# A change to a kernel

A Trainium2 kernel in raw Bass. Each change is traced through the code before it is run; then its result is given, and at the end why.

## The inputs

From the reference program:

~~~python
kernel_name = 'mk_adj_preln_d2_adj_r2_984c3d'
~~~

The reference program's inputs, by name, type and shape:

~~~text
x: float32 [32, 256, 128]
adj: float32 [256, 256]
L0_gnn_W1: float32 [256, 128]
L0_gnn_b1: float32 [256]
L0_gnn_g1: float32 [256]
L0_gnn_be1: float32 [256]
L0_gnn_W2: float32 [128, 256]
L0_gnn_b2: float32 [128]
L0_gnn_g2: float32 [128]
L0_gnn_be2: float32 [128]
L1_gnn_Wg0: float32 [128, 128]
L1_gnn_bg0: float32 [128]
L1_gnn_Wg1: float32 [128, 128]
L1_gnn_bg1: float32 [128]
L1_gnn_Wih: float32 [4, 512, 128]
L1_gnn_Whh: float32 [4, 512, 128]
L1_gnn_bih: float32 [4, 512]
L1_gnn_bhh: float32 [4, 512]
~~~

## The kernel

This version passes the check below. Parts that the changes do not touch are left out, as marked.

~~~python
import concourse.bass as bass
from concourse import mybir
from contextlib import ExitStack
F32 = mybir.dt.float32
F32R = mybir.dt.float32r
ALU = mybir.AluOpType
ACT = mybir.ActivationFunctionType
AX = mybir.AxisListType
P = 128
KIB = 1024
def gnn_lstm_kernel(nc, x, adj, W1, b1, g1, be1, W2, b2, g2, be2,
                    Wg0, bg0, Wg1, bg1, Wih, Whh, bih, bhh, out):
    B, N, D = x.shape
    TT = N // P
    HH = W1.shape[0] // P
    GB = 4
    NG = B // GB
    GC = GB * N
    BANK = 512
    CHUNKS = NG // 2
    CB = 2 * GB
    SKIP = Wih.shape[0]
# ... lines 23 to 25 left out
    R_B1, R_G1, R_BE1 = 0, HH, 2 * HH
# ... lines 27 to 29 left out
    R_BG = R_BHH + SKIP * GATES
    ROWS = R_BG + 2
    ctx = ExitStack()
    with ctx:
# ... lines 34 to 39 left out
        def at(name, shape, dt, offset):
            return nc.alloc_sbuf_tensor_at(name, shape, dt, offset=base + offset)
        NMAT = 2 * SKIP - 1
        SLOTS = 4
        AT_X, AT_Z, AT_Z2, AT_WL, AT_Y, AT_S, AT_R, AT_SMALL = (
            k * KIB for k in (0, 32, 96, 128, 156, 164, 180, 196))
        x_row = at("x_row", [P, B, TT, D], F32, AT_X)
        z1 = at("z1", [P, HH, NG, GC], F32, AT_Z)
        h_hi = at("h_hi", [P, CHUNKS, CB * N], F32R, AT_Z)
        h_lo = at("h_lo", [P, CHUNKS, CB * N], F32R, AT_Z + 32 * KIB)
        z2 = at("z2", [P, NG, GC], F32, AT_Z2)
        agg_hi = at("agg_hi", [P, 2, GC], F32R, AT_Z2)
        agg_lo = at("agg_lo", [P, 2, GC], F32R, AT_Z2 + 8 * KIB)
        ones = at("ones", [P, P], F32, AT_Z2 + 16 * KIB)
        ahat_hi = at("ahat_hi", [P, TT, N], F32R, AT_Z2 + 20 * KIB)
        ahat_lo = at("ahat_lo", [P, TT, N], F32R, AT_Z2 + 26 * KIB)
        raw_2 = at("raw_2", [P, HH * P], F32, AT_Z2 + 28 * KIB)
        raw_g = at("raw_g", [P, 2, D], F32, AT_Z2 + 29 * KIB)
        raw_v = at("raw_v", [ROWS, D], F32, AT_Z2 + 31 * KIB)
        normed2 = at("normed2", [P, 2, TT, GB, D], F32, AT_Z2)
        w1_hi = at("w1_hi", [P, HH, P], F32R, AT_Z2 + 22 * KIB)
        w1_lo = at("w1_lo", [P, HH, P], F32R, AT_Z2 + 23 * KIB)
        adj_t = at("adj_t", [P, TT, N], F32, AT_Z2 + 24 * KIB)
        mid_hi = at("mid_hi", [P, CHUNKS, BANK], F32R, AT_Z2)
        mid_lo = at("mid_lo", [P, CHUNKS, BANK], F32R, AT_Z2 + 8 * KIB)
        cell = at("cell", [P, CHUNKS, BANK], F32, AT_Z2 + 16 * KIB)
        sum_even = at("sum_even", [P, P, CB], F32, AT_Z2 + 24 * KIB)
        sum_odd = [at(f"sum_odd{k}", [P, P, CB], F32, offset)
                   for k, offset in enumerate((AT_Z2 + 28 * KIB, AT_R + 8 * KIB, AT_R + 12 * KIB))]
        wl_hi = at("wl_hi", [P, NMAT, GATES, P], F32R, AT_WL)
        wl_lo = at("wl_lo", [P, NMAT, GATES, P], F32R, AT_WL + NMAT * 2 * KIB)
        normed = at("normed", [P, 2, TT, GB, D], F32, AT_Y)
        y_col = at("y_col", [P, 2, GC], F32, AT_Y)
        s_hi = at("s_hi", [P, 2, GC], F32R, AT_S)
        s_lo = at("s_lo", [P, 2, GC], F32R, AT_S + 8 * KIB)
        r_t = at("r_t", [P, 2, GC], F32, AT_R)
        g_hi = at("g_hi", [P, 2, GC], F32R, AT_Z2 + 8 * KIB)
        g_lo = at("g_lo", [P, 2, GC], F32R, AT_R + 8 * KIB)
# ... lines 78 to 83 stand in the diff
        raw_1 = at("raw_1", [P, HH, D], F32, AT_Z + 52 * KIB)
        ahat_t = at("ahat_t", [P, TT, N], F32, AT_Z + 54 * KIB)
        lnst1 = at("lnst1", [P, CHUNKS, 2 * RG, 6], F32, AT_Z + 60 * KIB)
        lnt1 = at("lnt1", [P, CHUNKS, 6, 2 * RG], F32, AT_Z + 62 * KIB)
        w1_t = at("w1_t", [P, HH, P], F32, AT_Z + 56 * KIB)
        s_t = at("s_t", [P, 2, GC], F32, AT_S)
        adj_f = at("adj_f", [P, TT, N], F32, AT_S + 12 * KIB)
        agg_t = at("agg_t", [P, 2, GC], F32, AT_Z2)
        raw_l = at("raw_l", [P, NMAT, GATES, D], F32, AT_R)
        small = {"at": AT_SMALL}
        def sb(name, shape, dt=F32):
            t = at(name, shape, dt, small["at"])
            small["at"] += -(-row_bytes(shape) // 32) * 32
            return t
        ident = sb("ident", [P, P])
        ident_r = sb("ident_r", [P, P], F32R)
        adj_hi = sb("adj_hi", [P, TT, N], F32R)
        adj_lo = sb("adj_lo", [P, TT, N], F32R)
        wg_hi = sb("wg_hi", [P, P], F32R)
        wg_lo = sb("wg_lo", [P, P], F32R)
        wg_1 = sb("wg_1", [P, P])
        bias_rows = sb("bias_rows", [P, 2, N])
        vec = sb("vec", [P, ROWS])
        lbias = sb("lbias", [P, SKIP * GATES])
        mv = sb("mv", [P, 3, 2])
        sc_a = sb("sc_a", [P, 3])
        sh_a = sb("sh_a", [P, 3])
        deg = sb("deg", [P, 5, TT])
        bnt = sb("bnt", [P, 4, HH])
# ... lines 113 to 116 left out
        rstd1 = sb("rstd1", [P, CHUNKS, 2 * RG])
        shift1 = sb("shift1", [P, CHUNKS, 2 * RG])
        rstd = sb("rstd", [P, 2, RG])
        shift = sb("shift", [P, 2, RG])
        ps = ctx.enter_context(nc.psum_tensor("ps", [P, 8, BANK], F32))
        def both(first):
            return ps[:, first:first + 2, :].rearrange("p a c -> p (a c)")
        def sem(name):
            return ctx.enter_context(nc.semaphore(name))
        ld_adj, ld_w1, ld_w, ld_vec, ld_lstm = (sem(n) for n in ("ld_adj", "ld_w1", "ld_w", "ld_vec", "ld_lstm"))
        EARLY = 3
        LOADS = [(0, GB // 2), (GB // 2, GB // 2), (GB, GB)] + [(c * CB, CB) for c in range(1, CHUNKS)]
        ld_x = [sem(f"ld_x{n}") for n in range(len(LOADS))]
        BATCHES = [(g * GB, GB) for g in range(EARLY, 4)] + [(c * CB, CB) for c in range(2, CHUNKS)]
        FIRST_STATS = 2 * EARLY + len(BATCHES)
        FIRST_TILES = NG + EARLY
        FIRST_TAILS = NG - EARLY
        const_ready = sem("const_ready")
        adj_ps, adj_sb = sem("adj_ps"), sem("adj_sb")
        sums_ps = sem("sums_ps")
        scaled, ahat_ps = sem("scaled"), sem("ahat_ps")
        ahat_head, ahat_ready = sem("ahat_head"), sem("ahat_ready")
        w1_ps, w1_head, w1_ready = sem("w1_ps"), sem("w1_head"), sem("w1_ready")
        vec_ps, w2_ps, w2_sb = sem("vec_ps"), sem("w2_ps"), sem("w2_sb")
        early_ps, early_sb = sem("early_ps"), sem("early_sb")
        w1_whole, ahat_whole = sem("w1_whole"), sem("ahat_whole")
        rs_ps = sem("rs_ps")
        rs_read = sem("rs_read")
        whole_bank = sem("whole_bank")
        seeded_1, seeded_2 = sem("seeded_1"), sem("seeded_2")
        ident_ready = sem("ident_ready")
        wl_ps, wl_head, wl_done = sem("wl_ps"), sem("wl_head"), sem("wl_done")
        step = sem("step")
        pstep = sem("pstep")
        var_ready, root_ready = sem("var_ready"), sem("root_ready")
        st_ready, stat_ready = sem("st_ready"), sem("stat_ready")
# ... lines 153 to 158 stand in the diff
        y_ready, y_ps, x1_ready = sem("y_ready"), sem("y_ps"), sem("x1_ready")
        n_ready, n_head, n_tail = sem("n_ready"), sem("n_head"), sem("n_tail")
        agg2_ps, agg2_head, agg2_tail = (sem(n) for n in ("agg2_ps", "agg2_head", "agg2_tail"))
        r_ps, r_sb = sem("r_ps"), sem("r_sb")
        u_ps, u_head, u_tail = sem("u_ps"), sem("u_head"), sem("u_tail")
        h_ps, h_head, h_tail = sem("h_ps"), sem("h_head"), sem("h_tail")
        gates_ps = sem("gates_ps")
        gates_sb = sem("gates_sb")
        c_ready, tc_ready, h_done = sem("c_ready"), sem("tc_ready"), sem("h_done")
        even_ready, odd_ready = sem("even_ready"), sem("odd_ready")
        out_ps, row_ready = sem("out_ps"), sem("row_ready")
        out_done = sem("out_done")
        ACT_TILES = RG // 4
        def whole(g):
            return 2 * g + 2 if g < 2 else g + 3
        LSTM_BANK = {4: 3, 5: 0, 6: 1}
        HB = GB // 2
        def half_rows(v, h):
# ... lines 177 to 179 left out
        def batch_rows(first, graphs):
            return slice(first % CB // GB * RG, (first % CB + graphs) // GB * RG)
        def half_of_group(v, h):
            return half_tiles(v.rearrange("p (t b d) -> p t b d", t=TT, b=GB), h)
        STEPS = []
        for w in range(1, SKIP + 1):
            windows = N // w
            parts = -(-windows * CB // BANK)
            for part in range(parts):
                first, end = (-(-windows * k // parts) for k in (part, part + 1))
                for s in range(w):
                    STEPS.append((w, s, first, end - first))
# ... lines 192 to 216 left out
        UNIT, PIECE, ROW_BANK = {}, {}, {}
# ... lines 218 to 246 left out
        def cell_of(c, n):
            w, s, first, count = STEPS[n]
# ... lines 249 to 262 left out
        def _(sp):
            def load_x(n):
                first, graphs = LOADS[n]
                sp.dma_start(x_row[:, first:first + graphs, :, :],
                             x[first:first + graphs, :, :].rearrange("b (p t) d -> p b t d", t=TT)).then_inc(ld_x[n], 16)
# ... lines 268 to 273 left out
            sp.dma_start(raw_2[:, :], W2).then_inc(ld_w, 16)
# ... lines 275 to 280 left out
            for row, v in ((R_B1, b1), (R_G1, g1), (R_BE1, be1)):
                sp.dma_start(raw_v[row:row + HH, :], v.rearrange("(k p) -> k p", p=P)).then_inc(ld_vec, 16)
            for row, v in ((R_B2, b2), (R_G2, g2), (R_BE2, be2)):
                sp.dma_start(raw_v[row:row + 1, :], v.rearrange("(k p) -> k p", p=P)).then_inc(ld_vec, 16)
            for row, v in ((R_BG, bg0), (R_BG + 1, bg1)):
                sp.dma_start(raw_v[row:row + 1, :], v.rearrange("(k p) -> k p", p=P)).then_inc(ld_vec, 16)
            for row, v in ((R_BIH, bih), (R_BHH, bhh)):
                sp.dma_start(raw_v[row:row + SKIP * GATES, :], v.rearrange("w (q p) -> (w q) p", p=P)).then_inc(ld_vec, 16)
# ... lines 289 to 295 left out
        def _(pool):
            pool.memset(ident[:, :], 0.0).then_inc(const_ready, 1)
# ... lines 298 to 300 left out
            pool.memset(ones[:, :], 1.0).then_inc(const_ready, 1)
# ... lines 302 to 304 left out
            def link(instruction):
                links["value"] = links["value"] + 1
                instruction.then_inc(pstep, 1)
                pool.wait_ge(pstep, links["value"])
# ... lines 309 to 311 left out
            def layernorm_stats(n, stats, temps, rstd_, shift_, tiles):
# ... lines 313 to 327 left out
                pool.tensor_scalar(rstd_, half_r, 2.0, None, ALU.mult).then_inc(stat_ready, 1)
# ... lines 329 to 341 left out
            for g in range(EARLY):
                c, k = divmod(g, 2)
                rows = slice(k * RG, (k + 1) * RG)
                for h in range(2):
# ... lines 346 to 350 left out
                    pool.tensor_tensor(shift_, less_mean, root_, ALU.mult).then_inc(stat_ready, 1)
# ... lines 352 to 359 left out
            for n, (first, graphs) in enumerate(BATCHES):
                c, rows = first // CB, batch_rows(first, graphs)
                half_r, v4, less_mean2 = (lnt1[:, c, t, rows] for t in (2, 4, 5))
                pool.wait_ge(st_ready, 2 * EARLY + n + 1)
                link(pool.tensor_tensor(half_r, v4, powers[:, 0:v4.shape[-1]], ALU.pow))
                pool.tensor_tensor(shift1[:, c, rows], less_mean2, half_r, ALU.mult)
                pool.tensor_scalar(rstd1[:, c, rows], half_r, 2.0, None, ALU.mult).then_inc(stat_ready, 1)
                pool.wait_ge(stat_ready, 2 * EARLY + n + 1)
# ... lines 368 to 372 left out
            for g, h in ((g, h) for g in range(2) for h in range(2)):
# ... lines 374 to 377 left out
                pool.tensor_tensor(shift_, less_mean, root_, ALU.mult).then_inc(stat_ready, 1)
# ... lines 379 to 391 left out
        def _(pe):
# ... lines 393 to 415 left out
            def early_product(g):
                for c in range(2):
                    cols = slice(c * BANK, (c + 1) * BANK)
                    pe.wait_ge(early_sb, 2 * g + c + 1)
                    for hh in range(HH):
                        if g:
                            pe.wait_ge(z1_sb, 2 * (g - 1) + hh + 1)
# ... lines 423 to 426 left out
            def weights_1(g, hh, c):
                cols = slice(c * BANK, (c + 1) * BANK)
                return three(ps[:, 4 + 2 * hh + c, :], w1_hi[:, hh, :], w1_lo[:, hh, :],
                             agg_hi[:, g % 2, cols], agg_lo[:, g % 2, cols], True, True)
            def aggregate_1(g):
                pe.wait_ge(n_tail, g - EARLY + 1)
                if g - 2 < EARLY:
                    pe.wait_ge(early_sb, 2 * (g - 2) + 2)
                else:
                    pe.wait_ge(agg_tail, g - 2 - EARLY + 1)
                aggregate(g % 2, ahat_hi, ahat_lo, agg_ps)
            def first_product(g):
                pe.wait_ge(agg_tail, g - EARLY + 1)
                for hh in range(HH):
                    pe.wait_ge(z1_sb, 2 * (g - 1) + hh + 1)
                    for c in range(2):
                        last = weights_1(g, hh, c)
                    last.then_inc(z1_ps, 1)
            pe.wait_ge(const_ready, 3)
            pe.wait_ge(ld_adj, 16)
            for t in range(TT):
                for n in range(TT):
                    last = pe.matmul(ps[:, 7, t:t + 1], raw_a[:, n, t:N:TT], ones[:, 0:1], start=n == 0, stop=n == TT - 1)
            last.then_inc(sums_ps, 1)
            for m in range(TT):
                for n in range(TT):
                    last = pe.transpose(ps[:, 0, m * N + n * P:m * N + (n + 1) * P],
                                        raw_a[:, n, m:N:TT], ident[:, :])
            last.then_inc(adj_ps, 1)
            pe.wait_ge(scaled, 1)
            for m in range(TT):
                for n in range(TT):
                    last = pe.transpose(ps[:, 4 + m, n * P:(n + 1) * P],
                                        a_norm[:, n, m:N:TT], ident[:, :])
                last.then_inc(ahat_ps, 1)
            pe.wait_ge(ld_w1, 16)
            for k in range(HH):
                last = pe.transpose(ps[:, 6, k * P:(k + 1) * P], raw_1[:, k, :], ident[:, :])
            last.then_inc(w1_ps, 1)
            pe.wait_ge(ahat_whole, TT)
            pe.wait_ge(adj_sb, 1)
            early_aggregate(0)
            pe.wait_ge(w1_whole, 1)
            for g in range(1, EARLY):
                early_product(g - 1)
                early_aggregate(g)
            pe.wait_ge(ahat_ready, 1)
            pe.wait_ge(w1_ready, 1)
            aggregate_1(EARLY)
            early_product(EARLY - 1)
# ... lines 477 to 524 stand in the diff
                        last = pe.transpose(ps[:, bank + t, b * D:(b + 1) * D],
                                            y_col[:, k, b * N + t:(b + 1) * N:TT], ident[:, :])
                last.then_inc(y_ps, 1)
            for k, h in ((k, h) for k in range(2) for h in range(2)):
                pe.wait_ge(y_ready, 2 * k + h + 1)
                if (k, h) == (1, 1):
                    pe.wait_ge(wl_done, 5)
                for t in range(TT):
                    for b in range(HB):
                        first = (h * HB + b) * N + t
                        last = pe.transpose(ps[:, (4, 2)[k] + h, (t * HB + b) * D:(t * HB + b + 1) * D],
                                            y_col[:, k, first:first + N - t:TT], ident[:, :])
                last.then_inc(y_ps, 1)
            def first_aggregate(k, h):
                pe.wait_ge(n_act, FIRST_TILES + 2 * k + h + 1)
                pe.wait_ge(n_head, FIRST_TILES + 2 * k + h + 1)
                for b in range(h * HB, (h + 1) * HB):
                    for m in range(TT):
                        rows = slice((m * GB + b) * D, (m * GB + b + 1) * D)
                        last = pe.matmul(ps[:, 2 * k + h, (b % 2) * N:(b % 2 + 1) * N], s_t[:, k, rows], adj_f[:, m, :],
                                         start=m == 0 and b % 2 == 0, stop=m == TT - 1, skip_group_check=True)
# ... lines 546 to 557 left out
            def first_weights(i, k):
                pe.wait_ge(seeded_1, 2 * i + k + 1)
                for c in range(2):
                    pe.wait_ge(agg2_tail, 2 * (2 * i + k) + c + 1)
                    dst = ps[:, 4 + 2 * k + c, :]
                    cols = slice(c * BANK, (c + 1) * BANK)
                    three(dst, wg_hi[:, :], wg_lo[:, :], g_hi[:, k, cols], g_lo[:, k, cols],
                          False, True).then_inc(r_ps, 1)
            def second_weights(i, k, rows_of):
                if rows_of:
                    pe.wait_ge(x1_ready, whole(rows_of))
                for n in range(GB * TT):
                    if n % 4 == 0:
                        pe.wait_ge(r_sb, 2 * (2 * i + k) + n // 4 + 1)
                    cols = slice(n // TT * N + n % TT, (n // TT + 1) * N, TT)
# ... lines 573 to 576 left out
            def second_aggregate(i, k, graphs=range(GB)):
                pe.wait_ge(seeded_2, 2 * i + k + 1)
                for b in graphs:
                    if b % 2 == 0:
                        pe.wait_ge(u_tail, 2 * (2 * i + k) + b // 2 + 1)
                    for m in range(TT):
                        cols = slice(b * N + m * P, b * N + (m + 1) * P)
# ... lines 584 to 611 left out
            pe.wait_ge(z2_sb, 2 + NG)
# ... lines 613 to 617 left out
            pe.wait_ge(wl_done, NMAT)
# ... lines 619 to 639 left out
            def last_unit():
                c, n = final_unit
                w, s, first, count = STEPS[n]
# ... lines 643 to 657 left out
            def unit(c, n, within):
                w, s, first, count = STEPS[n]
                u = UNIT[c, n]
                cols = count * CB
                x_hi, x_lo = (seq(t, c, w, s, first, count) for t in (h_hi, h_lo))
                if w == 1:
                    pe.wait_ge(h_tail, 2 + (2 * c + 2 if u < 2 else NG))
                    if u == 1:
                        pe.wait_ge(h_tail, 2 + NG - 1)
# ... lines 667 to 716 left out
        def _(act):
            def normalise(dst, n, i, k, rstd_, shift_, tiles):
                for m in range(RG - tiles, RG):
                    t, b = divmod(m, GB)
                    last = act.activation(dst[:, k, t, b, :], x_row[:, i * CB + (k * GB + b), t, :], ACT.Identity,
                                          bias=shift_[:, m:m + 1], scale=rstd_[:, m:m + 1])
# ... lines 723 to 728 left out
            def rows_head(src, n, k):
                act.wait_ge(n_ready, n + 1)
                act.activation(s_hi[:, k, :], src[:, k, :, :, :].rearrange("p t b d -> p (t b d)"),
                               ACT.Relu).then_inc(n_head, 1)
            def early_rows(g, h):
# ... lines 734 to 738 left out
                for b in range(h * HB, (h + 1) * HB):
                    m = k * RG + GB + b
                    last = act.activation(normed[:, k, 1, b, :], x_row[:, g * GB + b, 1, :], ACT.Identity,
                                          bias=shift1[:, c, m:m + 1], scale=rstd1[:, c, m:m + 1])
                last.then_inc(n_act, 1)
            def early_rows_out(g, h):
# ... lines 745 to 749 left out
                act.activation(half_of_group(s_t[:, k, :], h), half_tiles(normed[:, k, :, :, :], h),
                               ACT.Relu).then_inc(n_head, 1)
            def early_aggregate_out(g, h):
                cols = slice(h * BANK, (h + 1) * BANK)
                act.wait_ge(early_ps, 2 * g + h + 1)
                act.activation(agg_t[:, g % 2, cols], ps[:, 2 * (g % 2) + h, :], ACT.Copy).then_inc(early_sb, 1)
            def aggregate_head(g):
                act.wait_ge(agg_ps, g - EARLY + 1)
                act.activation(agg_hi[:, g % 2, :], both(2 * (g % 2)), ACT.Copy).then_inc(agg_head, 1)
            def hidden(g):
                for hh in range(HH):
                    act.wait_ge(z1_ps, 2 * g + hh + 1)
                    act.activation(z1[:, hh, g, :], both(4 + 2 * hh), ACT.Copy).then_inc(z1_sb, 1)
            def next_rows_1(g):
                c, k = divmod(g, 2)
                batch = [n for n, (first, graphs) in enumerate(BATCHES) if first <= g * GB < first + graphs][0]
                act.wait_ge(stat_ready, 2 * EARLY + batch + 1)
                if g - 2 < EARLY:
                    act.wait_ge(n_head, 2 * (g - 2) + 2)
                else:
                    act.wait_ge(n_tail, g - 2 - EARLY + 1)
                rows = slice(k * RG, (k + 1) * RG)
                normalise(normed, EARLY + g, c, k, rstd1[:, c, rows], shift1[:, c, rows], ACT_TILES)
                if g - 2 < EARLY:
                    act.wait_ge(early_ps, 2 * (g - 2) + 2)
                else:
                    act.wait_ge(agg_ps, g - 2 - EARLY + 1)
                rows_head(normed, EARLY + g, k)
            act.wait_ge(adj_ps, 1)
            for m in range(TT):
                last = act.activation(adj_t[:, m, :].rearrange("p (j s) -> p s j", s=TT),
                                      ps[:, 0, m * N:(m + 1) * N].rearrange("p (s j) -> p s j", s=TT), ACT.Copy)
# ... lines 782 to 784 left out
            act.activation(ahat_t[:, 0, :].rearrange("p (j s) -> p s j", s=TT),
                           ps[:, 4, 0:N].rearrange("p (s j) -> p s j", s=TT), ACT.Identity,
                           scale=dinv[:, 0:1]).then_inc(ahat_whole, 1)
# ... lines 788 to 791 left out
            act.activation(w1_t[:, :, :].rearrange("p k c -> p (k c)"), ps[:, 6, 0:HH * P], ACT.Copy).then_inc(w1_whole, 1)
# ... lines 793 to 799 left out
            act.activation(w1_hi[:, :, :], w1_t[:, :, :], ACT.Copy).then_inc(w1_head, 1)
            act.wait_ge(ahat_whole, TT)
            act.activation(ahat_hi[:, :, :], ahat_t[:, :, :], ACT.Copy).then_inc(ahat_head, 1)
            for g in range(2, EARLY):
                hidden(g - 2)
                for h in range(2):
                    early_rows(g, h)
                    early_aggregate_out(g - 1, h)
                    early_rows_out(g, h)
            hidden(EARLY - 2)
            next_rows_1(EARLY)
            for h in range(2):
                early_aggregate_out(EARLY - 1, h)
            next_rows_1(EARLY + 1)
            for g in range(EARLY, NG):
                aggregate_head(g)
                if g == EARLY:
                    hidden(g - 1)
                if g + 2 < NG:
# ... lines 819 to 835 stand in the diff
            act.wait_ge(bn2_ready, 1)
            def batchnormed(i, k):
                act.wait_ge(y_ps, whole(2 * i + k - 2))
                if 2 * i + k == NG - 1:
                    act.wait_ge(z2_sb, 2 + NG)
                act.activation(y_col[:, k, :], z2[:, 2 * i + k, :], ACT.Identity,
                               bias=sh_a[:, 2:3], scale=sc_a[:, 2:3]).then_inc(y_ready, 1)
            def tanh_c(c, n):
                w, s, first, count = STEPS[n]
                u, cols = UNIT[c, n], count * CB
                act.wait_ge(c_ready, u + 1)
                act.activation(gate[:, u % SLOTS, 2, 0:cols], cell_of(c, n), ACT.Tanh).then_inc(tc_ready, 1)
            def last_gates_in(before):
                c, n = final_unit
                u, w = UNIT[c, n], STEPS[n][0]
                act.wait_ge(h_done, u - SLOTS + 1)
                g_ = gate[:, u % SLOTS, :, :]
                def taken(f, half):
                    act.wait_ge(gates_ps, gate_half_at(f, half))
                    col = (w - 1) * GATES + f
                    act.activation(g_[:, f, columns(half)], ps[:, half_bank(f, half), 0:BANK // 2],
                                   ACT.Tanh if f == 2 else ACT.Sigmoid,
                                   bias=lbias[:, col:col + 1]).then_inc(gates_sb, 1)
# ... lines 859 to 873 left out
            def gates_in(c, n, before):
                w, s, first, count = STEPS[n]
                cols, u = count * CB, UNIT[c, n]
                if u >= SLOTS:
                    act.wait_ge(h_done, u - SLOTS + 1)
                for f in gates_of(n):
                    act.wait_ge(gates_ps, GATE_AT[u, f])
                    col = (w - 1) * GATES + f
                    act.activation(gate[:, u % SLOTS, f, 0:cols], ps[:, bank_of(u, f), 0:cols],
                                   ACT.Tanh if f == 2 else ACT.Sigmoid,
                                   bias=lbias[:, col:col + 1]).then_inc(gates_sb, 1)
                    if f == 2 and before:
                        tanh_c(*before)
            def aggregated_head(i, k):
                act.wait_ge(agg2_ps, whole(2 * i + k))
                for c in range(2):
                    act.activation(g_hi[:, k, c * BANK:(c + 1) * BANK], ps[:, 2 * k + c, :], ACT.Copy).then_inc(agg2_head, 1)
            def first_aggregated_head(k, c):
                act.wait_ge(agg2_ps, 2 * k + c + 1)
                act.activation(g_hi[:, k, c * BANK:(c + 1) * BANK], ps[:, 2 * k + c, :], ACT.Copy).then_inc(agg2_head, 1)
            def first_weights_out(i, k):
                for c in range(2):
                    act.wait_ge(r_ps, 2 * (2 * i + k) + c + 1)
                    act.activation(r_t[:, k, c * BANK:(c + 1) * BANK], ps[:, 4 + 2 * k + c, :], ACT.Relu).then_inc(r_sb, 1)
            def seed(layer, k, done):
                act.activation(both(4 + 2 * k).rearrange("p (b t) -> p b t", b=GB),
                               bias_rows[:, layer, :].unsqueeze(1).broadcast_to((P, GB, N)), ACT.Copy).then_inc(done, 1)
# ... lines 901 to 909 left out
            def second_weights_head(i, k):
                for c in range(2):
                    act.wait_ge(u_ps, 2 * (2 * i + k) + c + 1)
                    act.activation(g_hi[:, k, c * BANK:(c + 1) * BANK], ps[:, 2 * k + c, :], ACT.Copy).then_inc(u_head, 1)
            def layers_head(i, k):
                act.wait_ge(h_ps, 2 * i + k + 1)
                act.activation(of_group(h_hi, i, k), by_node(4 + 2 * k), ACT.Relu).then_inc(h_head, 1)
# ... lines 917 to 947 left out
            def first_batchnormed(k, h):
                cols = slice(h * BANK, (h + 1) * BANK)
                act.activation(y_col[:, k, cols], z2[:, k, cols], ACT.Identity,
                               bias=sh_a[:, 2:3], scale=sc_a[:, 2:3]).then_inc(y_ready, 1)
            def first_rows(k, h):
# ... lines 953 to 955 left out
                for b in range(h * HB, (h + 1) * HB):
                    m = GB + b
                    last = act.activation(tiles[:, 1, b, :], x_row[:, k * GB + b, 1, :], ACT.Relu,
                                          bias=shift[:, k, m:m + 1], scale=rstd[:, k, m:m + 1])
                last.then_inc(n_act, 1)
                act.wait_ge(n_ready, FIRST_TILES + n + 1)
                act.activation(tiles[:, 0, h * HB:(h + 1) * HB, :], normed2[:, k, 0, h * HB:(h + 1) * HB, :],
                               ACT.Relu).then_inc(n_head, 1)
# ... lines 964 to 967 left out
            act.activation(z2[:, NG - 1, :], both(6), ACT.Copy).then_inc(z2_sb, 1)
# ... lines 969 to 998 left out
            for i in range(1, CHUNKS):
                graph_layers(i, i + 1 < CHUNKS, i + 3 < CHUNKS)
# ... lines 1001 to 1011 left out
        def _(dve):
            for s in (z2_sb, h_tail):
                dve.sem_inc(s, 2)
            links = {"value": 0}
            def link(instruction):
                links["value"] = links["value"] + 1
                instruction.then_inc(step, 1)
                dve.wait_ge(step, links["value"])
            def split(head, tail, src):
                link(dve.tensor_copy(head, src))
                return dve.tensor_tensor(tail, src, head.bitcast(F32), ALU.subtract)
            def rows_tail(src, n, k):
                dve.wait_ge(n_head, n + 1)
                dve.scalar_tensor_tensor(out=s_lo[:, k, :], in0=src[:, k, :, :, :].rearrange("p t b d -> p (t b d)"),
                                         scalar=0.0, in1=s_hi[:, k, :].bitcast(F32), op0=ALU.max,
                                         op1=ALU.subtract).then_inc(n_tail, 1)
            def row_stats(i, k):
                for t in range(TT):
                    for b in range(GB):
                        last = dve.bn_stats(lnst[:, k, t * GB + b, :], x_row[:, i * CB + (k * GB + b), t, :])
                last.then_inc(st_ready, 1)
            def batchnorm_affine(n, stats, first, width, rows, done):
                for k, s in enumerate(stats):
                    last = dve.bn_aggr(mv[:, first + k, :], s)
                link(last)
                mean, var = mv[:, first:first + width, 0], mv[:, first:first + width, 1]
# ... lines 1038 to 1049 stand in the diff
                    dve.scalar_tensor_tensor(out=shift_, in0=d, scalar=scale, in1=beta, op0=ALU.mult,
                                             op1=ALU.add).then_inc(done, 1)
                else:
                    link(dve.tensor_tensor(d, d, scale, ALU.mult))
                    dve.tensor_tensor(shift_, d, beta, ALU.add).then_inc(done, 1)
            def row_tiles(g, graphs):
                ready = [n for n, (first, count) in enumerate(LOADS) if first <= g * GB + graphs[0] < first + count][0]
                dve.wait_ge(ld_x[ready], 16)
                c, k = divmod(g, 2)
                for b in graphs:
                    for t in range(TT):
                        last = dve.bn_stats(lnst1[:, c, k * RG + t * GB + b, :], x_row[:, g * GB + b, t, :])
                return last
            def early_stats(g, h):
                link(row_tiles(g, range(h * HB, (h + 1) * HB)))
            def early_affine(g, h):
                c, k = divmod(g, 2)
                rows = slice(k * RG, (k + 1) * RG)
                for t in range(TT):
                    for b in range(h * HB, (h + 1) * HB):
                        last = dve.bn_aggr(first_mv[:, t * GB + b, :], lnst1[:, c, k * RG + t * GB + b, :])
                link(last)
                mean, var = (half_rows(first_mv[:, :, v], h) for v in range(2))
                dve.tensor_scalar(half_rows(lnt1[:, c, 5, rows], h), mean, -1.0, None, ALU.mult)
# ... lines 1074 to 1080 left out
            def batch_stats(n):
                first, graphs = BATCHES[n]
                for g in range(first // GB, (first + graphs) // GB):
                    last = row_tiles(g, range(GB))
                link(last)
                c, rows = first // CB, batch_rows(first, graphs)
# ... lines 1087 to 1091 left out
                link(dve.tensor_tensor(both_, stats[:, :, 2], stats[:, :, 5], ALU.add))
                dve.tensor_tensor(sq, diff, diff, ALU.mult)
                dve.tensor_scalar(less_mean2, mean2, -1.0, None, ALU.mult)
                link(dve.tensor_scalar(v4, both_, 4.0 / D, 4.0 * EPS, ALU.mult, ALU.add))
                dve.tensor_tensor(v4, v4, sq, ALU.add).then_inc(st_ready, 1)
            def aggregate_tail(g):
                dve.wait_ge(agg_head, g - EARLY + 1)
                dve.tensor_tensor(agg_lo[:, g % 2, :], both(2 * (g % 2)), agg_hi[:, g % 2, :].bitcast(F32),
                                  ALU.subtract).then_inc(agg_tail, 1)
            def hidden_stats(g):
                for hh in range(HH):
                    dve.wait_ge(z1_sb, 2 * g + hh + 1)
                    for c in range(2):
                        dve.bn_stats(st1[:, hh, 2 * g + c, :],
                                     z1[:, hh, g, c * BANK:(c + 1) * BANK]).then_inc(step, 1)
                        links["value"] = links["value"] + 1
# ... lines 1108 to 1111 left out
            for t in range(TT):
                last = dve.tensor_tensor(ahat_t[:, t, 0:P], raw_a[:, t, t:N:TT], ident[:, :], ALU.mult)
            link(last)
            link(dve.reduce_sum(diag, ahat_t[:, :, 0:P], axis=AX.X))
            link(dve.scalar_tensor_tensor(out=rest, in0=row, scalar=1.0, in1=diag, op0=ALU.add, op1=ALU.subtract))
# ... lines 1117 to 1121 left out
            for t in range(TT):
                block_ = raw_a[:, t, t:N:TT]
                last = dve.tensor_tensor(block_, block_, ident[:, :], ALU.add)
            link(last)
            dve.wait_ge(root_ready, 1)
            for t in range(TT):
                last = dve.tensor_scalar(a_norm[:, t, :], raw_a[:, t, :], dinv[:, t:t + 1], None, ALU.mult)
            last.then_inc(scaled, 1)
            early_stats(0, 1)
            dve.wait_ge(ahat_ps, 2)
            dve.tensor_scalar(ahat_t[:, 1, :].rearrange("p (j s) -> p s j", s=TT),
                              ps[:, 5, 0:N].rearrange("p (s j) -> p s j", s=TT), dinv[:, 1:2], None,
                              ALU.mult).then_inc(ahat_whole, 1)
            early_affine(0, 1)
            for g, h in [(g, h) for g in range(1, EARLY) for h in range(2)]:
                early_stats(g, h)
                early_affine(g, h)
            batch_stats(0)
            w1_parts()
            hidden_stats(0)
            batch_stats(1)
            hidden_stats(1)
# ... lines 1144 to 1159 stand in the diff
                                         ALU.mult)
            last.then_inc(rs_read, 1)
            dve.tensor_tensor(lbias[:, :], vec[:, R_BIH:R_BIH + SKIP * GATES], vec[:, R_BHH:R_BHH + SKIP * GATES], ALU.add)
            dve.tensor_copy(ident_r[:, :], ident[:, :])
            split(adj_hi[:, :, :], adj_lo[:, :, :], adj_t[:, :, :])
            dve.tensor_copy(adj_f[:, :, :], adj_t[:, :, :])
            dve.wait_ge(ld_w, 48)
            split(wg_hi[:, :], wg_lo[:, :], raw_g[:, 0, :])
            dve.tensor_copy(wg_1[:, :], raw_g[:, 1, :])
            def lstm_tail(n, bank):
                dve.wait_ge(wl_head, n + 1)
                dve.tensor_tensor(wl_lo[:, n, :, :].rearrange("p q c -> p (q c)"), bank,
                                  wl_hi[:, n, :, :].rearrange("p q c -> p (q c)").bitcast(F32),
                                  ALU.subtract).then_inc(wl_done, 1)
            def second_out(i, k):
                dve.wait_ge(z2_ps, 2 * i + k + 1)
                dve.tensor_copy(z2[:, 2 * i + k, :], both(4 + 2 * k)).then_inc(z2_sb, 1)
                dve.wait_ge(z2_sb, 2 + 2 * i + k + 1)
                for c in range(2):
                    dve.bn_stats(st2[:, 2 * (2 * i + k) + c, :],
                                 z2[:, 2 * i + k, c * BANK:(c + 1) * BANK]).then_inc(step, 1)
            with dve.Fori(0, CHUNKS - 1) as i:
# ... lines 1182 to 1184 left out
            lstm_tail(CHUNKS - 1, ps[:, CHUNKS - 1, :])
            second_out(CHUNKS - 1, 0)
            for c in range(2):
                dve.wait_ge(z2_ps, NG + c)
                dve.bn_stats(st2[:, 2 * NG - 2 + c, :], ps[:, 6 + c, :]).then_inc(last_stats, 1)
            links["value"] = links["value"] + NG * 2 - 2
            dve.wait_ge(step, links["value"])
            dve.wait_ge(last_stats, 2)
            batchnorm_affine(2, [st2[:, :, :]], HH, 1, (R_B2, R_G2, R_BE2), bn2_ready)
# ... lines 1194 to 1200 left out
            def first_half_group(k, h):
# ... lines 1202 to 1204 left out
                link(dve.tensor_tensor(rows, ps[:, (4, 2)[k] + h, :].rearrange("p (t b d) -> p t b d", t=TT, b=HB), rows, ALU.add))
# ... lines 1206 to 1216 left out
            def first_aggregated_tail(k, c):
                cols = slice(c * BANK, (c + 1) * BANK)
# ... lines 1219 to 1221 left out
            def aggregated_tail(i, k):
                for c in range(2):
                    cols = slice(c * BANK, (c + 1) * BANK)
# ... lines 1225 to 1227 left out
            def second_weights_tail(i, k):
                for c in range(2):
                    cols = slice(c * BANK, (c + 1) * BANK)
# ... lines 1231 to 1290 left out
            def count(instruction):
# ... lines 1292 to 1294 left out
            def result(c, n):
                w, s, first, count = STEPS[n]
                return gate[:, UNIT[c, n] % SLOTS, 3, 0:count * CB]
            def h_product(c, n):
# ... lines 1299 to 1301 left out
                if n == LAST:
                    odd = sum_odd[c % 3][:, 1:P:2, :]
                    dve.tensor_tensor(odd, o_.rearrange("p (t b) -> p t b", b=CB), tc_.rearrange("p (t b) -> p t b", b=CB),
                                      ALU.mult).then_inc(h_done, 1)
                    return None
                return count(dve.tensor_tensor(o_, o_, tc_, ALU.mult))
            def h_parts(c, n):
                w, s, first, windows = STEPS[n]
# ... lines 1310 to 1343 left out
            def last_unit(before):
# ... lines 1345 to 1361 left out
                def half_product(half):
                    dve.wait_ge(tc_ready, u + 1 + half)
                    odd = sum_odd[c % 3][:, 1:P:2, half * GB:(half + 1) * GB]
                    dve.tensor_tensor(odd, of_gate(3, half), of_gate(2, half),
                                      ALU.mult).then_inc(h_done, 1)
# ... lines 1367 to 1379 left out
            for kind, *which in ORDER:
# ... lines 1381 to 1387 left out
                w, s, first, windows = STEPS[n]
                cols, u = windows * CB, UNIT[c, n]
# ... lines 1390 to 1397 left out
                if s == 0:
                    dve.tensor_tensor(c_, i_, g_, ALU.mult).then_inc(c_ready, 1)
# ... lines 1400 to 1436 left out
~~~

## The check

Each version is built for the chip and then run in the instruction-level simulator with its race detector on. The run must end, and the outputs must be finite and agree with the reference within bounds. A version can fail by a data race, a semaphore race, a deadlock, NaN or inf, wrong values, a read of memory that it has not written, or a refusal by the build. The simulator fills memory that was never written with NaN and refuses most reads of bytes that still belong to an earlier tile.

## Change 1, to the kernel above

~~~diff
--- before.py
+++ after.py
@@ -78,6 +78,7 @@
         gate = at("gate", [P, SLOTS, GATES, BANK], F32, AT_Y)
         st1 = at("st1", [P, HH, 2 * NG, 6], F32, AT_R + 15 * KIB)
         st2 = at("st2", [P, 2 * NG, 6], F32, AT_Y)
+        st_f = at("st_f", [P, HH, 5, 6], F32, AT_Y + 9 * KIB)
         w2_t = at("w2_t", [P, HH, P], F32, AT_R + 14 * KIB)
         raw_a = at("raw_a", [P, TT, N], F32, AT_Z + 48 * KIB)
         a_norm = at("a_norm", [P, TT, N], F32, AT_Z + 50 * KIB)
@@ -153,6 +154,7 @@
         n_act = sem("n_act")
         agg_ps, agg_head, agg_tail = (sem(n) for n in ("agg_ps", "agg_head", "agg_tail"))
         z1_ps, z1_sb = sem("z1_ps"), sem("z1_sb")
+        last_ps, last_read, vec_read = sem("last_ps"), sem("last_read"), sem("vec_read")
         bn1_ready, bn2_ready = sem("bn1_ready"), sem("bn2_ready")
         hid_ready, z2_ps, z2_sb = sem("hid_ready"), sem("z2_ps"), sem("z2_sb")
         last_stats = sem("last_stats")
@@ -477,48 +479,64 @@
             for g in range(EARLY, NG - 1):
                 aggregate_1(g + 1)
                 first_product(g)
-            first_product(NG - 1)
+            pe.wait_ge(agg_tail, NG - 1 - EARLY)
             pe.wait_ge(ld_vec, 16 * 10)
-            pe.wait_ge(z1_sb, 2 * NG)
-            pe.transpose(ps[:, 5, 0:ROWS], raw_v[:, :], ident[0:ROWS, 0:ROWS]).then_inc(vec_ps, 1)
+            pe.transpose(ps[:, 1, 0:ROWS], raw_v[:, :], ident[0:ROWS, 0:ROWS]).then_inc(vec_ps, 1)
             pe.wait_ge(ld_w, 48)
             for k in range(HH):
-                last = pe.transpose(ps[:, 6, k * P:(k + 1) * P], raw_2[:, k * P:(k + 1) * P], ident[:, :])
+                last = pe.transpose(ps[:, 1, P + k * P:P + (k + 1) * P], raw_2[:, k * P:(k + 1) * P], ident[:, :])
             last.then_inc(w2_ps, 1)
-            for m in range(TT):
-                last = pe.matmul(ps[:, 7, 0:N], ones[:, :], adj_t[:, m, :], start=m == 0, stop=m == TT - 1)
-            last.then_inc(rs_ps, 1)
-            def transpose_lstm(first, count):
-                for n in range(first, first + count):
+            pe.wait_ge(agg_tail, NG - EARLY)
+            for hh in range(HH):
+                pe.wait_ge(z1_sb, 2 * (NG - 2) + hh + 1)
+                for c in range(2):
+                    weights_1(NG - 1, hh, c).then_inc(last_ps, 1)
+            def transpose_lstm(matrices):
+                for n in matrices:
                     for q in range(GATES):
                         last = pe.transpose(ps[:, LSTM_BANK.get(n, n), q * P:(q + 1) * P], raw_l[:, n, q, :], ident[:, :])
                     last.then_inc(wl_ps, 1)
             pe.wait_ge(ld_lstm, 16 * NMAT)
-            transpose_lstm(0, 4)
+            transpose_lstm((0, 2, 3))
+            pe.wait_ge(vec_read, 1)
             pe.wait_ge(w2_sb, 1)
-            pe.wait_ge(rs_read, 1)
+            transpose_lstm((1,))
+            pe.wait_ge(z1_sb, 2 * NG)
+            pe.wait_ge(last_read, 2 * HH)
+            for m in range(TT):
+                last = pe.matmul(ps[:, 7, 0:N], ones[:, :], adj_t[:, m, :], start=m == 0, stop=m == TT - 1)
+            last.then_inc(rs_ps, 1)
             def second_product(i, k):
                 pe.wait_ge(z2_sb, 2 * i + k + 1)
                 for hh in range(HH):
-                    pe.wait_ge(hid_ready, HH * (2 * i + k) + hh + 1)
+                    pe.wait_ge(hid_ready, HH * (2 * i + k) + hh + 2)
                     for c in range(2):
                         last = pe.matmul(ps[:, 4 + 2 * k + c, :], w2_t[:, hh, :],
                                          z1[:, hh, 2 * i + k, c * BANK:(c + 1) * BANK],
                                          start=hh == 0, stop=hh == HH - 1, skip_group_check=True)
                 last.then_inc(z2_ps, 1)
-            with pe.Fori(0, CHUNKS - 1) as i:
+            pe.wait_ge(z2_sb, 1)
+            for hh in range(HH):
+                for c in range(2):
+                    pe.wait_ge(hid_ready, c + 1 if hh == 0 else HH + 1)
+                    last = pe.matmul(ps[:, 4 + c, :], w2_t[:, hh, :], z1[:, hh, 0, c * BANK:(c + 1) * BANK],
+                                     start=hh == 0, stop=hh == HH - 1, skip_group_check=True)
+            last.then_inc(z2_ps, 1)
+            pe.wait_ge(rs_read, 1)
+            second_product(0, 1)
+            with pe.Fori(1, CHUNKS - 1) as i:
                 for k in range(2):
                     second_product(i, k)
             second_product(CHUNKS - 1, 0)
             pe.wait_ge(z2_sb, NG)
-            pe.wait_ge(hid_ready, HH * NG)
+            pe.wait_ge(hid_ready, HH * NG + 1)
             for c in range(2):
                 for hh in range(HH):
                     last = pe.matmul(ps[:, 6 + c, :], w2_t[:, hh, :], z1[:, hh, NG - 1, c * BANK:(c + 1) * BANK],
                                      start=hh == 0, stop=hh == HH - 1, skip_group_check=True)
                 last.then_inc(z2_ps, 1)
             pe.wait_ge(wl_done, 4)
-            transpose_lstm(4, NMAT - 4)
+            transpose_lstm(range(4, NMAT))
             def rows_again(k, bank):
                 for t in range(TT):
                     for b in range(GB):
@@ -819,17 +837,27 @@
                     next_rows_1(g + 2)
                 if g > EARLY:
                     hidden(g - 1)
-            hidden(NG - 1)
+            for hh in range(HH):
+                act.wait_ge(last_read, 2 * hh + 2)
+                act.activation(z1[:, hh, NG - 1, :], both(4 + 2 * hh), ACT.Copy).then_inc(z1_sb, 1)
             def lstm_head(n, bank):
-                act.wait_ge(wl_ps, n + 1)
+                act.wait_ge(wl_ps, max(n + 1, CHUNKS))
                 act.activation(wl_hi[:, n, :, :].rearrange("p q c -> p (q c)"), bank, ACT.Copy).then_inc(wl_head, 1)
+            def hidden_relu(g, hh, cols):
+                v = z1[:, hh, g, cols]
+                act.activation(v, v, ACT.Relu, bias=sh_a[:, hh:hh + 1], scale=sc_a[:, hh:hh + 1]).then_inc(hid_ready, 1)
             act.wait_ge(bn1_ready, 1)
-            with act.Fori(0, CHUNKS) as i:
+            for c in range(2):
+                hidden_relu(0, 0, slice(c * BANK, (c + 1) * BANK))
+            hidden_relu(0, 1, slice(0, GC))
+            for hh in range(HH):
+                hidden_relu(1, hh, slice(0, GC))
+            lstm_head(0, ps[:, 0, :])
+            act.wait_ge(z1_sb, 2 * NG)
+            for i in range(1, CHUNKS):
                 for k in range(2):
                     for hh in range(HH):
-                        v = z1[:, hh, 2 * i + k, :]
-                        act.activation(v, v, ACT.Relu, bias=sh_a[:, hh:hh + 1],
-                                       scale=sc_a[:, hh:hh + 1]).then_inc(hid_ready, 1)
+                        hidden_relu(2 * i + k, hh, slice(0, GC))
                 lstm_head(i, ps[:, i, :])
             for n in range(CHUNKS, NMAT):
                 lstm_head(n, ps[:, LSTM_BANK[n], :])
@@ -1038,12 +1066,12 @@
                 v, root, mu, d = (bnt[:, t, 0:width] for t in range(4))
                 scale, shift_ = sc_a[:, first:first + width], sh_a[:, first:first + width]
                 dve.tensor_scalar(v, var, EPS, None, ALU.add).then_inc(var_ready, 1)
-                if n == 1:
-                    dve.wait_ge(vec_ps, 1)
-                    link(dve.tensor_copy(vec[:, :], ps[:, 5, 0:ROWS]))
                 bias, gamma, beta = (vec[:, r:r + width] for r in rows)
                 link(dve.tensor_tensor(mu, mean, bias, ALU.add))
                 link(dve.tensor_tensor(d, bias, mu, ALU.subtract))
+                if n == 1:
+                    dve.wait_ge(w2_ps, 1)
+                    dve.tensor_copy(w2_t[:, :, :], ps[:, 1, P:P + HH * P].rearrange("p (k c) -> p k c", k=HH)).then_inc(w2_sb, 1)
                 dve.wait_ge(root_ready, n + 1)
                 link(dve.tensor_tensor(scale, root, gamma, ALU.mult))
                 if width == 1:
@@ -1144,16 +1172,36 @@
             rows_tail(normed, EARLY + EARLY, EARLY % 2)
             batch_stats(2)
             rows_tail(normed, EARLY + EARLY + 1, (EARLY + 1) % 2)
-            for g in range(EARLY, NG):
+            for g in range(EARLY, NG - 1):
                 aggregate_tail(g)
                 if g + 2 < NG:
                     rows_tail(normed, EARLY + g + 2, g % 2)
                 hidden_stats(g - 1)
-            hidden_stats(NG - 1)
             dve.wait_ge(step, links["value"])
-            batchnorm_affine(1, [st1[:, hh, :, :] for hh in range(HH)], 0, HH, (R_B1, R_G1, R_BE1), bn1_ready)
-            dve.wait_ge(w2_ps, 1)
-            dve.tensor_copy(w2_t[:, :, :], ps[:, 6, 0:HH * P].rearrange("p (k c) -> p k c", k=HH)).then_inc(w2_sb, 1)
+            count = (NG - 2) * GC / 2
+            for part in (0, 3):
+                last = dve.memset(st_f[:, :, 0, part:part + 1], count)
+            for hh in range(HH):
+                last = dve.bn_aggr(mv[:, hh, :], st1[:, hh, 0:2 * (NG - 2), :])
+            link(last)
+            for part in (1, 4):
+                dve.tensor_copy(st_f[:, :, 0, part:part + 1], mv[:, 0:HH, 0:1])
+                last = dve.tensor_scalar(st_f[:, :, 0, part + 1:part + 2], mv[:, 0:HH, 1:2], count, None, ALU.mult)
+            link(last)
+            dve.wait_ge(vec_ps, 1)
+            dve.tensor_copy(vec[:, :], ps[:, 1, 0:ROWS]).then_inc(vec_read, 1)
+            dve.wait_ge(vec_read, 1)
+            aggregate_tail(NG - 1)
+            for hh in range(HH):
+                dve.wait_ge(z1_sb, 2 * (NG - 2) + hh + 1)
+                for c in range(2):
+                    dve.bn_stats(st_f[:, hh, 1 + c, :], z1[:, hh, NG - 2, c * BANK:(c + 1) * BANK])
+            for hh in range(HH):
+                for c in range(2):
+                    dve.wait_ge(last_ps, 2 * hh + c + 1)
+                    dve.bn_stats(st_f[:, hh, 3 + c, :], ps[:, 4 + 2 * hh + c, :]).then_inc(last_read, 1)
+            dve.wait_ge(last_read, 2 * HH)
+            batchnorm_affine(1, [st_f[:, hh, :, :] for hh in range(HH)], 0, HH, (R_B1, R_G1, R_BE1), bn1_ready)
             dve.wait_ge(rs_ps, 1)
             for layer in range(2):
                 last = dve.tensor_scalar(bias_rows[:, layer, :], ps[:, 7, 0:N], vec[:, R_BG + layer:R_BG + layer + 1], None,
~~~

### Trace

1. Diff, hunk by hunk.
- Buffers: `st_f` [P, HH, 5, 6] is added at `AT_Y + 9 * KIB`.
- Semaphores: `last_ps`, `last_read` and `vec_read` are added.
- PE: the vec and W2 transposes move to bank 1, before the last group. That group signals `last_ps`. LSTM matrices go in the order 0, 2, 3, 1. The row sums move later. Group 0's second product is peeled, and `hid_ready` thresholds rise by one.
- ACT: group 7's copy waits on `last_read`, `lstm_head` waits on `max(n + 1, CHUNKS)`, and group 0's relu is split by column half.
- DVE `batchnorm_affine`: the vec copy leaves and the W2 copy enters.
- DVE tail: statistics of groups 0..5 are folded into one `st_f` entry, and groups 6 and 7 are added.

2. Shapes. z1 spans 64 KiB, z2 spans 32 KiB and a bank holds 512 columns. With two banks per group this gives N=256, TT=2, GC=1024, HH=2, NG=8, CHUNKS=4, NMAT=7, SKIP=4. `raw_v` has 6+3+16+16+2 = 43 rows.

3. Do the bytes of `st_f` belong to someone else? `AT_Y + 9 KiB` is 165 KiB, past `normed` (156..164) and inside `s_hi[:, 0]` (164..168). The last group there is 6. The PE reads it in aggregate(6), whose `agg_ps` reaches 4. ACT then raises `agg_head` to 4, and DVE's `dve.wait_ge(agg_head, g - EARLY + 1)` at g=6 waits for exactly 4. The memset comes later on DVE, and no group 8 rewrites `s_hi[:, 0]`, so the overlap is ordered.

4. Is every `st_f` field written before `bn_aggr`? For slot 0, the memsets give fields 0 and 3, the copies give 1 and 4, and the scalars give 2 and 5. Slots 1 and 2 come from z1 of group 6, and slots 3 and 4 from PSUM. `dve.wait_ge(last_read, 2 * HH)` follows the last write. The count is 6*1024/2 = 3072 per half and field 2 is count*var, matching the use of fields 2 and 5 in `batch_stats`. `st1` entries 0..11 come from `hidden_stats` 0..5, and the loop now ends at g=6 with `hidden_stats(5)`. The `step` wait covers them. A PSUM source for `bn_stats` is legal, since VectorE reads PSUM.

5. `mv` is read by the copies, then overwritten by the second `bn_aggr`. The intervening `link(last)` and `last_read` wait close this. The later `def count` rebinds the Python name after the number's last use.

6. Group 7 on banks 4..7. PE waits for `z1_sb` 13 and 14, so ACT has emptied group 6's banks. Each (hh, c) raises `last_ps` to 1..4. DVE reads bank 4+2hh+c after that value and raises `last_read`. ACT reads banks 4,5 after 2 and banks 6,7 after 4. PE is then on other banks, and the three parties take turns.

7. Bank 1 needs the same treatment. PE: `pe.wait_ge(agg_tail, NG - 1 - EARLY)` is 4, so aggregate 6 has left banks 0 and 1. It writes `ps[:, 1, 0:ROWS]`, columns 0..42, and raises `vec_ps`. It then waits only for `ld_w` 48 before `pe.transpose(ps[:, 1, P + k * P:P + (k + 1) * P], ...)`, columns 128..383 of the same bank. DVE: `dve.wait_ge(vec_ps, 1)` followed by `dve.tensor_copy(vec[:, :], ps[:, 1, 0:ROWS])`. Does anything order that read against the two W2 transposes?

8. Search for the order. `vec_read` is awaited by PE only after `transpose_lstm((0, 2, 3))`, after the W2 transposes. `w2_ps` is awaited by DVE only inside `batchnorm_affine`, after the vec copy. DVE's earlier waits (`z1_sb` up to 12, `agg_head` 4, `step`) rest on PE work issued before the vec transpose. `last_ps` follows the copy. No edge runs either way.

9. Is disjoint data enough? The Trainium skill's PSUM page says a TensorE write and a VectorE read of one bank and quadrant at once raise a collision even at disjoint columns, and it asks for guarding by bank. The transposes write all 128 partitions, so every quadrant is shared. The removed version had vec in bank 5 and W2 in bank 6, so this pairing is new. DVE has the `bn_stats` of group 5 to do before reaching the copy, so a run may not overlap in time; the pair still has no order.

10. The later bank 1 uses hold. W2 is read after `w2_ps`, and matrix 1 waits for `vec_read` 1 and `w2_sb` 1.

11. `hid_ready`: group 0 gives 1, 2 and 3, group 1 gives 4 and 5, and group 7 ends at 17. The peeled code waits 1, 2, 3. `second_product(0, 1)` waits 2+0+2 = 4, then 5. A middle trip, group 4, waits 10 and 11. The last waits 17. All counts agree.

12. Deadlock? ACT's `lstm_head(0)` needs `wl_ps` 4. PE needs `w2_sb`, which DVE raises before `bn1_ready`. PE then needs `z1_sb` 16, whose copies ACT issues before waiting for `bn1_ready`. `rs_ps` follows without needing ACT, so no cycle appears in the printed lines. `z1_ps` now ends at 14; the printed waits ask no more, and left-out waits cannot be judged.

13. z2 aliases. z2 group 0 overwrites `agg_hi[:, 0]`, group 4 overwrites `ones` and group 6 overwrites `adj_t`. DVE has waited for `last_ps` 4 and `rs_ps`, and its own `adj_t` reads precede the `link` in `split(wg_hi[:, :], wg_lo[:, :], raw_g[:, 0, :])`, whose wait on `step` covers them. Row sums in bank 7 are read before `rs_read`, which PE awaits before banks 6 and 7 are used again; group 0's product uses only 4 and 5.

14. Weighing. Arithmetic, aliases and counts close. The one open pair is the DVE read of vec in bank 1 against PE's W2 transposes into bank 1, with no semaphore between them. The bytes are disjoint and the timing favours separation, so a byte-level check would let it through. A check by bank should report it. The forecast is a PSUM bank conflict.

Verdict before the run: it fails with a data race (chance of passing: 42 in 100).

### Result

The version failed with a data race.

~~~text
PsumBankConflict: PSUM bank conflict (core 0): DVE READ(ps) and the earlier PE WRITE(ps) both use PSUM bank 1, partitions 0-31, and nothing orders them: the earlier instruction is PE instruction #221 and engine DVE is only synchronized with PE instructions through #219.
Prior Instruction I-759 :  PE Matmult out=[dt.float32@ps_set+768:[[4096, 128], [1, 128]]] in=[dt.float32@ident_98_set:[[128, 128], [1, 128]], dt.float32@raw_2_59_set+128:[[256, 128], [1, 128]]] start_tensor_calc=True stop_tensor_calc=True is_transpose=True tile_size=(128, 128) tile_position=(0, 0)  update:S[w2_ps]++1
Current Instruction I-4605 : DVE TensorCopy wait:S[vec_ps]>=1 out=[dt.float32@vec_106_set:[[43, 128], [1, 43]]] in=[dt.float32@ps_set+512:[[4096, 128], [1, 43]]]  update:S[vec_read]++1
~~~

## Trying a fix

Steps 7 to 9 found this: I-4605 is the DVE copy into `vec`, I-759 a W2 transpose, PE #221, both in bank 1; DVE knows PE through #219. The vector transpose needs its own bank. Bank 0 is free at `agg_tail` 4; matrix 0 must then await `vec_read`.

~~~diff
--- before.py
+++ after.py
@@ -482,5 +482,5 @@
             pe.wait_ge(agg_tail, NG - 1 - EARLY)
             pe.wait_ge(ld_vec, 16 * 10)
-            pe.transpose(ps[:, 1, 0:ROWS], raw_v[:, :], ident[0:ROWS, 0:ROWS]).then_inc(vec_ps, 1)
+            pe.transpose(ps[:, 0, 0:ROWS], raw_v[:, :], ident[0:ROWS, 0:ROWS]).then_inc(vec_ps, 1)
             pe.wait_ge(ld_w, 48)
             for k in range(HH):
@@ -498,6 +498,7 @@
                     last.then_inc(wl_ps, 1)
             pe.wait_ge(ld_lstm, 16 * NMAT)
-            transpose_lstm((0, 2, 3))
+            transpose_lstm((2, 3))
             pe.wait_ge(vec_read, 1)
+            transpose_lstm((0,))
             pe.wait_ge(w2_sb, 1)
             transpose_lstm((1,))
@@ -1190,5 +1191,5 @@
             link(last)
             dve.wait_ge(vec_ps, 1)
-            dve.tensor_copy(vec[:, :], ps[:, 1, 0:ROWS]).then_inc(vec_read, 1)
+            dve.tensor_copy(vec[:, :], ps[:, 0, 0:ROWS]).then_inc(vec_read, 1)
             dve.wait_ge(vec_read, 1)
             aggregate_tail(NG - 1)
~~~

W2 alone stays in bank 1 until `w2_sb`, and the vectors alone stay in bank 0 until `vec_read`, so no unordered pair is left there. `lstm_head` still waits for all four transposes, so the order 2, 3, 0, 1 changes no count. DVE raises `vec_read` without needing any LSTM transpose, so no cycle is added. The remaining risk is a second fault in the early W2 copy or the folded statistics, hidden until now. Chance of passing: 83 in 100.

The patched version passed the check.

The pass confirms that separate banks cure the fault and that the order 2, 3, 0, 1 fits `lstm_head`, whose wait asks for all four. The patched version was not run on a chip. The first and third hunks belong together, since they move the write and its read to the same bank; no hunk ran alone. The sentence of the try that matrix 0 must then await `vec_read` asks for more than the code needs. PE passes `pe.wait_ge(agg_tail, NG - EARLY)` before any LSTM transpose. DVE raises `agg_tail` to that value, 5, in `aggregate_tail(NG - 1)`, after its own `dve.wait_ge(vec_read, 1)`. So matrix 0's write to bank 0 was already ordered after the copy, and the second hunk only states that order again. The change otherwise stays whole. The printed lines show no second place that needs mending.

## Why change 1 failed

The rule is on the Trainium skill's PSUM page, and the message applies it: guard by bank and quadrant, not by address. The columns are disjoint; the bank and partitions are shared. The replaced code kept vec in bank 5 and W2 in bank 6.

On a chip, if the accesses overlap, the page gives error 1004 and mostly wrong data in the read (not run); the missing order is real.

The trace in hindsight. Steps 7 to 9 decided it, and they hold. Recounted against the code, the 43 rows, columns 128..383, `z1_sb` 12, 13 and 14, and `hid_ready` 4, 10, 11 and 17 all hold.

Step 9's remark that a run may not overlap in time is a guess about timing; the check needed only the missing order. Step 12's end value 14 for `z1_ps` rests partly on left-out lines. No second fault was named. The patched version, which moves the vector transpose to bank 0 and matrix 0 behind `vec_read`, settles for the check the doubts of steps 3, 11, 12 and 13.

To carry over. When results that had separate PSUM banks are packed into one, check each reader on another engine against each other TensorE write into that bank and the same quadrants: one of the two must wait for the other, even where the columns are disjoint.
